# Longer lead of scan states ahead of the next group's attention units

A Trainium2 kernel in raw Bass, reviewed for correctness before it was run.

## The reference

~~~python
import numpy as np
import jax
import jax.numpy as jnp
def _softmax(x, axis=-1):
    return jax.nn.softmax(x, axis=axis)
def _gelu(x):
    return jax.nn.gelu(x, approximate=True)
def _silu(x):
    return jax.nn.silu(x)
def _sigmoid(x):
    return jax.nn.sigmoid(x)
def _layernorm(x, axis=-1, eps=1e-05):
    m = jnp.mean(x, axis=axis, keepdims=True)
    v = jnp.var(x, axis=axis, keepdims=True)
    return (x - m) / jnp.sqrt(v + eps)
def _scatter_add(tgt, idx, src, axis=0):
    return tgt.at[idx].add(src)
def _segment_sum(src, seg, n):
    return jax.ops.segment_sum(src, seg, n)
kernel_name = 'mk_perceiver_d1_seqx_r2_0f4abe'
def setup_inputs(seed: int=0):
    np.random.seed(seed)
    _w = jnp.asarray
    def _rec_inputs():
        import jax
        import jax.numpy as jnp
        _rk = jax.random.key(seed)
        x = 7.22e-05 + 1 * jax.random.normal(jax.random.fold_in(_rk, 1), (16, 64, 512), jnp.float32)
        _lenS = 64 - jax.random.randint(jax.random.fold_in(_rk, 7), (16,), 0, max(1, 64 // 4) + 1, jnp.int32)
        _lenS2 = 512 - jax.random.randint(jax.random.fold_in(_rk, 8), (16,), 0, max(1, 512 // 4) + 1, jnp.int32)
        _ctx_1024P = jax.random.normal(jax.random.fold_in(_rk, 11), (16, 16, 512), jnp.float32)
        _ctx_1024c = jax.random.dirichlet(jax.random.fold_in(_rk, 511), 0.3 * jnp.ones((16,), jnp.float32), (16, 512))
        _ctx_1024t = jnp.einsum('bsk,bkd->bsd', _ctx_1024c, _ctx_1024P)
        _ctx_1024t = _ctx_1024t * jax.lax.rsqrt(jnp.mean(jnp.square(_ctx_1024t)) + 1e-12) * 0.953939
        ctx_1024 = 4.13588e-05 + 0.999923 * (_ctx_1024t + 0.3 * jax.random.normal(jax.random.fold_in(_rk, 611), (16, 512, 512), jnp.float32))
        return (x, ctx_1024)
    x, ctx_1024 = _rec_inputs()
    def _L0_xattn_setup():
        import jax, jax.numpy as jnp
        import numpy as np
        H = 16
        DK = 64
        D_MODEL = 512
        key = jax.random.key(seed)
        ks = jax.random.split(key, 9)
        B, T, D = (4, 1024, D_MODEL)
        scale = 1.0 / np.sqrt(D)
        return {'Q': jax.random.normal(ks[0], (B, T, D), dtype=jnp.float32), 'K': jax.random.normal(ks[1], (B, T, D), dtype=jnp.float32), 'V': jax.random.normal(ks[2], (B, T, D), dtype=jnp.float32), 'Wq': jax.random.normal(ks[3], (D, D), dtype=jnp.float32) * scale, 'bq': jax.random.normal(ks[4], (D,), dtype=jnp.float32) * scale, 'Wk': jax.random.normal(ks[5], (D, D), dtype=jnp.float32) * scale, 'bk': jax.random.normal(ks[6], (D,), dtype=jnp.float32) * scale, 'Wv': jax.random.normal(ks[7], (D, D), dtype=jnp.float32) * scale, 'bv': jax.random.normal(ks[8], (D,), dtype=jnp.float32) * scale}
    _L0_xattn_all = _L0_xattn_setup()
    _L0_xattn_in = {k: v for k, v in _L0_xattn_all.items() if k in ('Wq', 'bq', 'Wk', 'bk', 'Wv', 'bv')}
    del _L0_xattn_all
    def _L0_attn_setup():
        import jax, jax.numpy as jnp
        import numpy as np
        D_MODEL = 512
        D_STATE = 16
        D_CONV = 4
        EXPAND = 2
        D_INNER = D_MODEL * EXPAND
        BATCH = 4
        SEQLEN = 2048
        def _selective_scan(xc, delta, A, B, C, D):
            batch, seqlen, d_inner = xc.shape
            d_state = A.shape[1]
            def step(h, inp):
                x_t, dt, B_t, C_t = inp
                A_disc = jnp.exp(dt[:, :, None] * A[None])
                h = A_disc * h + dt[:, :, None] * B_t[:, None, :] * x_t[:, :, None]
                y_t = jnp.einsum('bds,bs->bd', h, C_t) + D[None, :] * x_t
                return (h, y_t)
            h0 = jnp.zeros((batch, d_inner, d_state), xc.dtype)
            xs = (jnp.swapaxes(xc, 0, 1), jnp.swapaxes(delta, 0, 1), jnp.swapaxes(B, 0, 1), jnp.swapaxes(C, 0, 1))
            _, ys = jax.lax.scan(step, h0, xs)
            return jnp.swapaxes(ys, 0, 1)
        key = jax.random.key(seed)
        ks = jax.random.split(key, 10)
        s = 1.0 / np.sqrt(D_MODEL)
        si = 1.0 / np.sqrt(D_INNER)
        return {'x': jax.random.normal(ks[0], (BATCH, SEQLEN, D_MODEL), jnp.float32), 'x_proj_w': jax.random.normal(ks[1], (D_INNER, D_MODEL), jnp.float32) * s, 'dt_proj_w': jax.random.normal(ks[2], (D_INNER, D_MODEL), jnp.float32) * s, 'dt_proj_b': jax.random.normal(ks[3], (D_INNER,), jnp.float32) * 0.1, 'A_log': jax.random.normal(ks[4], (D_INNER, D_STATE), jnp.float32), 'D': jnp.ones((D_INNER,), jnp.float32), 'B_proj_w': jax.random.normal(ks[5], (D_STATE, D_MODEL), jnp.float32) * s, 'C_proj_w': jax.random.normal(ks[6], (D_STATE, D_MODEL), jnp.float32) * s, 'conv_w': jax.random.normal(ks[7], (D_INNER, 1, D_CONV), jnp.float32) * 0.5, 'conv_b': jax.random.normal(ks[8], (D_INNER,), jnp.float32) * 0.1, 'out_proj_w': jax.random.normal(ks[9], (D_MODEL, D_INNER), jnp.float32) * si}
    _L0_attn_all = _L0_attn_setup()
    _L0_attn_in = {k: v for k, v in _L0_attn_all.items() if k in ('x_proj_w', 'dt_proj_w', 'dt_proj_b', 'A_log', 'D', 'B_proj_w', 'C_proj_w', 'conv_w', 'conv_b', 'out_proj_w')}
    del _L0_attn_all
    def _L0_ffn_setup():
        import jax, jax.numpy as jnp
        import numpy as np
        TOP_K = 4
        N_GROUP = 4
        TOPK_GROUP = 2
        ROUTED_SCALING = 1.0
        def _route(x_flat, gate_weight, e_bias):
            T = x_flat.shape[0]
            E = gate_weight.shape[0]
            logits = jnp.einsum('th,eh->te', x_flat, gate_weight)
            scores = jax.nn.sigmoid(logits)
            scores_for_choice = scores + e_bias[None, :]
            grp = scores_for_choice.reshape(T, N_GROUP, E // N_GROUP)
            top2, _ = jax.lax.top_k(grp, 2)
            group_scores = top2.sum(axis=-1)
            _, group_idx = jax.lax.top_k(group_scores, TOPK_GROUP)
            group_mask = jax.nn.one_hot(group_idx, N_GROUP, dtype=scores.dtype).sum(axis=1)
            score_mask = jnp.repeat(group_mask, E // N_GROUP, axis=1)
            tmp_scores = jnp.where(score_mask > 0, scores_for_choice, 0.0)
            _, topk_idx = jax.lax.top_k(tmp_scores, TOP_K)
            topk_weight = jnp.take_along_axis(scores, topk_idx, axis=1)
            denom = topk_weight.sum(axis=-1, keepdims=True) + 1e-20
            topk_weight = topk_weight / denom * ROUTED_SCALING
            return (topk_idx, topk_weight)
        key = jax.random.key(seed)
        k1, k2, k3, k4, k5 = jax.random.split(key, 5)
        B, S, H, I, E = (1, 1024, 512, 256, 16)
        hidden_states = jax.random.normal(k1, (B, S, H), dtype=jnp.float32)
        gate_weight = jax.random.normal(k2, (E, H), dtype=jnp.float32) * (1.0 / np.sqrt(H))
        e_bias = jnp.zeros((E,), dtype=jnp.float32)
        gate_proj = jax.random.normal(k3, (E, I, H), dtype=jnp.float32) * 0.02
        up_proj = jax.random.normal(k4, (E, I, H), dtype=jnp.float32) * 0.02
        down_proj = jax.random.normal(k5, (E, H, I), dtype=jnp.float32) * 0.02
        return {'hidden_states': hidden_states, 'gate_weight': gate_weight, 'e_bias': e_bias, 'gate_proj': gate_proj, 'up_proj': up_proj, 'down_proj': down_proj}
    _L0_ffn_all = _L0_ffn_setup()
    _L0_ffn_in = {k: v for k, v in _L0_ffn_all.items() if k in ('gate_weight', 'e_bias', 'gate_proj', 'up_proj', 'down_proj')}
    del _L0_ffn_all
    return {'x': x, 'ctx_1024': ctx_1024, 'L0_xattn_Wq': _L0_xattn_in['Wq'], 'L0_xattn_bq': _L0_xattn_in['bq'], 'L0_xattn_Wk': _L0_xattn_in['Wk'], 'L0_xattn_bk': _L0_xattn_in['bk'], 'L0_xattn_Wv': _L0_xattn_in['Wv'], 'L0_xattn_bv': _L0_xattn_in['bv'], 'L0_attn_x_proj_w': _L0_attn_in['x_proj_w'], 'L0_attn_dt_proj_w': _L0_attn_in['dt_proj_w'], 'L0_attn_dt_proj_b': _L0_attn_in['dt_proj_b'], 'L0_attn_A_log': _L0_attn_in['A_log'], 'L0_attn_D': _L0_attn_in['D'], 'L0_attn_B_proj_w': _L0_attn_in['B_proj_w'], 'L0_attn_C_proj_w': _L0_attn_in['C_proj_w'], 'L0_attn_conv_w': _L0_attn_in['conv_w'], 'L0_attn_conv_b': _L0_attn_in['conv_b'], 'L0_attn_out_proj_w': _L0_attn_in['out_proj_w'], 'L0_ffn_gate_weight': _L0_ffn_in['gate_weight'], 'L0_ffn_e_bias': _L0_ffn_in['e_bias'], 'L0_ffn_gate_proj': _L0_ffn_in['gate_proj'], 'L0_ffn_up_proj': _L0_ffn_in['up_proj'], 'L0_ffn_down_proj': _L0_ffn_in['down_proj']}
def reference(x, ctx_1024, L0_xattn_Wq, L0_xattn_bq, L0_xattn_Wk, L0_xattn_bk, L0_xattn_Wv, L0_xattn_bv, L0_attn_x_proj_w, L0_attn_dt_proj_w, L0_attn_dt_proj_b, L0_attn_A_log, L0_attn_D, L0_attn_B_proj_w, L0_attn_C_proj_w, L0_attn_conv_w, L0_attn_conv_b, L0_attn_out_proj_w, L0_ffn_gate_weight, L0_ffn_e_bias, L0_ffn_gate_proj, L0_ffn_up_proj, L0_ffn_down_proj):
    import jax
    import jax.numpy as jnp
    def _L0_xattn_ref(Q, K, V, Wq, bq, Wk, bk, Wv, bv):
        import jax, jax.numpy as jnp
        import numpy as np
        H = 16
        DK = 64
        D_MODEL = 512
        B = Q.shape[0]
        def proj(x, W, b):
            y = jnp.einsum('btd,ed->bte', x, W) + b
            return y.reshape(B, -1, H, DK).transpose(0, 2, 1, 3)
        q = proj(Q, Wq, bq)
        k = proj(K, Wk, bk)
        v = proj(V, Wv, bv)
        scores = jnp.einsum('bhqd,bhkd->bhqk', q, k) / jnp.sqrt(jnp.float32(DK))
        attn = jax.nn.softmax(scores, axis=-1)
        out = jnp.einsum('bhqk,bhkd->bhqd', attn, v)
        return out.transpose(0, 2, 1, 3).reshape(B, -1, D_MODEL)
    def _L0_attn_ref(x, x_proj_w, dt_proj_w, dt_proj_b, A_log, D, B_proj_w, C_proj_w, conv_w, conv_b, out_proj_w):
        import jax, jax.numpy as jnp
        import numpy as np
        D_MODEL = 512
        D_STATE = 16
        D_CONV = 4
        EXPAND = 2
        D_INNER = D_MODEL * EXPAND
        BATCH = 4
        SEQLEN = 2048
        def _selective_scan(xc, delta, A, B, C, D):
            batch, seqlen, d_inner = xc.shape
            d_state = A.shape[1]
            def step(h, inp):
                x_t, dt, B_t, C_t = inp
                A_disc = jnp.exp(dt[:, :, None] * A[None])
                h = A_disc * h + dt[:, :, None] * B_t[:, None, :] * x_t[:, :, None]
                y_t = jnp.einsum('bds,bs->bd', h, C_t) + D[None, :] * x_t
                return (h, y_t)
            h0 = jnp.zeros((batch, d_inner, d_state), xc.dtype)
            xs = (jnp.swapaxes(xc, 0, 1), jnp.swapaxes(delta, 0, 1), jnp.swapaxes(B, 0, 1), jnp.swapaxes(C, 0, 1))
            _, ys = jax.lax.scan(step, h0, xs)
            return jnp.swapaxes(ys, 0, 1)
        seqlen = x.shape[1]
        x_inner = x @ x_proj_w.T
        xc = jax.lax.conv_general_dilated(jnp.swapaxes(x_inner, 1, 2), conv_w, window_strides=(1,), padding=[(D_CONV - 1, 0)], dimension_numbers=('NCH', 'OIH', 'NCH'), feature_group_count=D_INNER)
        xc = jnp.swapaxes(xc + conv_b[None, :, None], 1, 2)
        xc = jax.nn.silu(xc)
        B = x @ B_proj_w.T
        C = x @ C_proj_w.T
        delta = jax.nn.softplus(x @ dt_proj_w.T + dt_proj_b)
        A = -jnp.exp(A_log.astype(jnp.float32))
        y = _selective_scan(xc, delta, A, B, C, D)
        return y @ out_proj_w.T
    def _L0_ffn_ref(hidden_states, gate_weight, e_bias, gate_proj, up_proj, down_proj):
        import jax, jax.numpy as jnp
        import numpy as np
        TOP_K = 4
        N_GROUP = 4
        TOPK_GROUP = 2
        ROUTED_SCALING = 1.0
        def _route(x_flat, gate_weight, e_bias):
            T = x_flat.shape[0]
            E = gate_weight.shape[0]
            logits = jnp.einsum('th,eh->te', x_flat, gate_weight)
            scores = jax.nn.sigmoid(logits)
            scores_for_choice = scores + e_bias[None, :]
            grp = scores_for_choice.reshape(T, N_GROUP, E // N_GROUP)
            top2, _ = jax.lax.top_k(grp, 2)
            group_scores = top2.sum(axis=-1)
            _, group_idx = jax.lax.top_k(group_scores, TOPK_GROUP)
            group_mask = jax.nn.one_hot(group_idx, N_GROUP, dtype=scores.dtype).sum(axis=1)
            score_mask = jnp.repeat(group_mask, E // N_GROUP, axis=1)
            tmp_scores = jnp.where(score_mask > 0, scores_for_choice, 0.0)
            _, topk_idx = jax.lax.top_k(tmp_scores, TOP_K)
            topk_weight = jnp.take_along_axis(scores, topk_idx, axis=1)
            denom = topk_weight.sum(axis=-1, keepdims=True) + 1e-20
            topk_weight = topk_weight / denom * ROUTED_SCALING
            return (topk_idx, topk_weight)
        B, S, H = hidden_states.shape
        E = gate_proj.shape[0]
        x = hidden_states.reshape(-1, H).astype(jnp.float32)
        topk_idx, topk_weight = _route(x, gate_weight, e_bias)
        combine = (jax.nn.one_hot(topk_idx, E, dtype=x.dtype) * topk_weight[..., None]).sum(axis=1)
        g = jnp.einsum('th,eih->tei', x, gate_proj)
        u = jnp.einsum('th,eih->tei', x, up_proj)
        act = jax.nn.silu(g) * u
        expert_out = jnp.einsum('tei,ehi->teh', act, down_proj)
        y = jnp.einsum('teh,te->th', expert_out, combine)
        return y.reshape(B, S, H)
    x = x + _L0_xattn_ref(_layernorm(x, axis=-1), ctx_1024, ctx_1024, L0_xattn_Wq, L0_xattn_bq, L0_xattn_Wk, L0_xattn_bk, L0_xattn_Wv, L0_xattn_bv)
    x = x + _L0_attn_ref(_layernorm(x, axis=-1), L0_attn_x_proj_w, L0_attn_dt_proj_w, L0_attn_dt_proj_b, L0_attn_A_log, L0_attn_D, L0_attn_B_proj_w, L0_attn_C_proj_w, L0_attn_conv_w, L0_attn_conv_b, L0_attn_out_proj_w)
    x = x + _L0_ffn_ref(_layernorm(x, axis=-1), L0_ffn_gate_weight, L0_ffn_e_bias, L0_ffn_gate_proj, L0_ffn_up_proj, L0_ffn_down_proj)
    return x
_drawn_inputs = setup_inputs
def setup_inputs(seed=0):
    import zlib
    import numpy as np
    out = dict(_drawn_inputs(seed))
    spreads = {'L0_attn_D': (1.0, 0.2), 'L0_ffn_e_bias': (0.0, 0.8)}
    factors = {'L0_xattn_bq': 3.773,
     'L0_xattn_bk': 8.0,
     'L0_ffn_gate_weight': 8.0,
     'L0_ffn_gate_proj': 8.0,
     'L0_ffn_up_proj': 8.0,
     'L0_ffn_down_proj': 8.0}
    for name, (base, spread) in spreads.items():
        noise = np.random.default_rng([zlib.crc32(name.encode()), seed]).standard_normal(out[name].shape)
        drawn = base * np.exp(spread * noise) if base else spread * noise
        out[name] = jnp.asarray(drawn.astype(out[name].dtype))
    for name, factor in factors.items():
        out[name] = (out[name] * factor).astype(out[name].dtype)
    return out
~~~

## The kernel before

This version passed the check below.

Parts that the change does not touch are left out, as marked.

~~~python
from contextlib import ExitStack
import concourse.bass as bass
from concourse import mybir
ALU = mybir.AluOpType
ACT = mybir.ActivationFunctionType
F32 = mybir.dt.float32
F32R = mybir.dt.float32r
AX_X = mybir.AxisListType.X
P = 128
D = 512
DC = D // P
T = 64
NB = 16
S_CTX = 512
KEYS = S_CTX // 2
KC = KEYS // P
G = 4
GB = NB // G
GT = GB * T
NT = GT // P
NU = 2 * GB
TI = T // 2
H = 8
DH = D // H
Q = H * TI
QB = Q // P
DI = 1024
NBK = DI // P
NS = 16
SW = NBK * GT
TAPS = 4
E = 16
TOPK = 4
I = 256
IC = I // P
NG = 4
PIECES = 2
RAW = 5
CA = G - 1
JA = E * CA
JOBS = JA + E
SCAN_FROM = 4
SCAN_JOBS = 39
OUT_JOB = SCAN_FROM + SCAN_JOBS + 1
BK_PER_NORM = 512 // (NT * P)
EPS = 1e-5
RESET = 1e30
C_BQ = 0
C_BV = C_BQ + DC
C_DTB = C_BV + DC
C_CW = C_DTB + NBK
C_CB = C_CW + NBK * TAPS
C_D = C_CB + NBK
C_A = C_D + NBK
C_BK = C_A + NBK * NS
C_EB = C_BK + DC * H
C_T4 = C_EB + E
C_T16 = C_T4 + NG * NG
C_ID = C_T16 + E * E
C_END = C_ID + P
def job(j):
    return (j // CA, j // CA, j % CA) if j < JA else (E + j - JA, j - JA, G - 1)
def first_job(c):
    return c if c < CA else JA
def x_item(j):
    return j + 2 * min(j + 1, CA) + (2 if j >= JA else 0)
def y_item(j):
    return j + (1 if j >= OUT_JOB else 0)
def last_job(k):
    return CA * (k + 1) - 1 if k < E else JA + k - E
def splits(j):
    out = []
    for k in range(1, 2 * E):
        f = CA * k if k < E else JA + k - E
        at = (max(f - 4, -1), f - 3) if k <= E else (f - 2, f - 2)
        out += [(k, p) for p in range(PIECES) if at[p] == j]
    return out
SCAN_PARTS = 4
STATS_UNIT = 3
def scan_parts(j):
    return [(q // SCAN_PARTS, q % SCAN_PARTS) for q in range(SCAN_PARTS, NS * SCAN_PARTS)
            if SCAN_FROM + (q - SCAN_PARTS) * SCAN_JOBS // ((NS - 1) * SCAN_PARTS) == j]
def perceiver_block(nc, x, ctx_t, ctx_n, wq_t, wk, wv_t, xp_t, dt_t, bc_t, ow_t, gate_t,
                    eg_t, eu_t, ed_t, params, bc_dram, out):
    with ExitStack() as es:
        def sb(name, cols, dtype=F32, stack=es):
            return stack.enter_context(nc.sbuf_tensor(name, [P, cols], dtype))
        def sem(name):
            return es.enter_context(nc.semaphore(name))
        xs_ = sb("x_tokens", G * NT * D)
        xs = xs_[:, :].rearrange("p (n d) -> p n d", d=D)
        nrm_ = sb("normed", 2 * NT * D)
        nrm = nrm_[:, :].rearrange("p (n d) -> p n d", d=D)
        sb8 = nrm_[0:H, 0:NU * Q].rearrange("p (u h i) -> p u h i", u=NU, h=H)
        bcT = nrm_[0:2 * NS, 0:GT]
        comb_ = sb("comb", G * NT * E)
        xT_ = sb("normed_t", DC * GT)
        xT = xT_[:, :].rearrange("p (c t) -> p c t", c=DC)
        ow_ = sb("out_w", NBK * D)
        ow = ow_[:, :].rearrange("p (k d) -> p k d", k=NBK)
        dA_ = sb("decay", 2 * SW)
        dA = [dA_[:, s * SW:(s + 1) * SW] for s in range(2)]
        hs_ = sb("state", SW)
        acc_ = sb("y_acc", SW)
        acc = acc_[:, :].rearrange("p (k t) -> p k t", k=NBK)
        del_1 = sb("delta_odd", SW)
        u_1 = sb("u_odd", SW)
        bcs_ = sb("bc_bcast", 4 * GT)
        bcs = [bcs_[:, s * 2 * GT:(s + 1) * 2 * GT].rearrange("p (w t) -> p w t", w=2) for s in range(2)]
        par = sb("params", C_END)
        gwt_ = sb("gate_weights", DC * E)
        gwt = gwt_[:, :].rearrange("p (c n) -> p c n", c=DC)
        ident = par[:, C_ID:C_ID + P]
        lgs = [sb(f"route_logits_{c}", NT * E)[:, :] for c in range(G)]
        sc, sfc, gs = (sb(f"route_{n}", NT * E)[:, :] for n in ("score", "choice", "group"))
        st_ = sb("stats", 6 * G * NT)
        mv_ = sb("mean_var", 2 * NT)
        rstd = sb("rstd", NT)
        mv1_ = sb("mean_var_x", 2 * G * NT)
        rstd1 = sb("rstd_x", G * NT)
        nmax = sb("neg_max", 2 * QB)
        rsum = sb("row_sum", 2 * QB)
        ones8 = sb("ones", 1)
        epsc = sb("eps", 1)
        with ExitStack() as early:
            ctx_ = sb("ctx", 2 * (DC * KEYS + KC * D), stack=early)
            ctxT = [ctx_[:, s * 2048:s * 2048 + 1024].rearrange("p (c k) -> p c k", c=DC) for s in range(2)]
            ctxN = [ctx_[:, s * 2048 + 1024:s * 2048 + 2048].rearrange("p (j d) -> p j d", j=KC) for s in range(2)]
            w_ = sb("attn_weights", 3 * DC * D, stack=early)
            wq, wkt, wv = (w_[:, k * 2048:(k + 1) * 2048].rearrange("p (c d) -> p c d", c=DC) for k in range(3))
            pp_ = sb("probs", 4 * QB * KEYS, stack=early)
            prob = [pp_[:, s * 512:(s + 1) * 512].rearrange("p (b k) -> p b k", b=QB) for s in range(2)]
            probT = [pp_[:, 1024 + s * 512:1536 + s * 512].rearrange("p (j q) -> p j q", j=KC) for s in range(2)]
            qT_ = sb("q_t", DC * GT, stack=early)
            qT = qT_[:, :].rearrange("p (m t) -> p m t", m=DC)
            del_0 = sb("delta_even", SW, stack=early)
            u_0 = sb("u_even", SW, stack=early)
            XP = GB * (T + TAPS - 1)
            xi_ = sb("conv_in", 2 * 2 * XP, stack=early)
            xi = [xi_[:, s * 2 * XP:(s + 1) * 2 * XP].rearrange("p (k t) -> p k t", t=T + TAPS - 1) for s in range(2)]
            bcw_ = sb("bc_weights", DC * 2 * NS, stack=early)
            bcw = bcw_[:, :].rearrange("p (c n) -> p c n", c=DC)
            QT_ = sb("queries_ctx", NU * DC * Q, stack=early)
            QT = QT_[:, :].rearrange("p (u c q) -> p u c q", u=NU, c=DC)
            dtw = QT_[:, 0:4096].rearrange("p (c n) -> p c n", c=DC)
            xp = QT_[:, 4096:8192].rearrange("p (c n) -> p c n", c=DC)
            sp_tmp = QT_[:, 0:SW]
            th_tmp = QT_[:, SW:2 * SW]
        del_s = [del_0[:, :], del_1[:, :]]
        u_s = [u_0[:, :], u_1[:, :]]
        dlt, u = ([a.rearrange("p (k t) -> p k t", k=NBK) for a in v] for v in (del_s, u_s))
        raw = [sb(f"raw_w{q}", 1024)[:, :] for q in range(3)]
        def gate_up_slot(s):
            return [[sb(f"w_{n}{p}_{s}", 1024, F32R)[:, :].rearrange("p (c i) -> p c i", c=DC) for p in range(PIECES)]
                    for n in ("hi", "lo")]
        def input_slot(s):
            return [sb(f"x_{n}_{s}", DC * GT, F32R)[:, :] for n in ("hi", "lo")]
        def down_slot(s):
            return sb(f"w_down_{s}", IC * D)[:, :].rearrange("p (i d) -> p i d", i=IC)
        w_gu = [gate_up_slot(0)]
        xm = [input_slot(0), input_slot(1)]
        hid = [sb(f"hidden_{s}", IC * GT)[:, :] for s in range(2)]
        w_dn = [down_slot(0)]
        w_gu.append(gate_up_slot(1))
        xm.append(input_slot(2))
        w_dn.append(down_slot(1))
        raw += [sb(f"raw_w{q}", 1024)[:, :] for q in range(3, RAW)]
        rank_ = sb("rank_scratch", 2 * NT * E * E)
        rk1, rk2 = (rank_[:, k * NT * E * E:(k + 1) * NT * E * E] for k in range(2))
        bank = [es.enter_context(nc.psum_tensor(f"bank{i}", [P, 512], F32)) for i in range(8)]
        X = [(bank[0], bank[1]), (bank[2], bank[3])]
        Y = [(bank[4], bank[5]), (bank[6], bank[7])]
        par_in = sem("params_in")
        x_in = sem("x_in")
        xr_in = sem("x_rest_in")
        sw_in = sem("small_w_in")
        wq_in = sem("wq_in")
        wk_in = sem("wk_in")
        wv_in = sem("wv_in")
        ctxT_in = [sem(f"ctx_t_in{s}") for s in range(2)]
        ctxN_in = [sem(f"ctx_n_in{s}") for s in range(2)]
        dtw_in = sem("dt_w_in")
        xpw_in = sem("xp_w_in")
        ow_in = sem("out_w_in")
        raw_in = [sem(f"raw_w_in{q}") for q in range(RAW)]
        down_in = [sem(f"down_w_in{s}") for s in range(2)]
        bc_in = [sem(f"bc_in{s}") for s in range(2)]
        bc_out = sem("bc_written")
        out_done = sem("out_done")
        act_step = sem("act_step")
        dve_step = sem("dve_step")
        aexp = sem("a_exp")
        ones_rdy = sem("constants_ready")
        pad_rdy = sem("conv_pads_ready")
        var_rdy = sem("var_ready")
        std_rdy = sem("std_ready")
        nrm_rdy = sem("norm_ready")
        a_full = sem("bankA_full")
        a_free = sem("bankA_free")
        d_full = sem("bankD_full")
        d_free = sem("bankD_free")
        sb8_rdy = sem("qbk_ready")
        q_full = sem("ctx_queries_full")
        q_free = sem("ctx_queries_copied")
        s_full = sem("scores_full")
        nm_rdy = sem("neg_max_ready")
        p_exp = sem("probs_exp")
        sum_rdy = sem("sum_inverted")
        p_nrm = sem("probs_normed")
        t_full = sem("probsT_full")
        t_copied = sem("probsT_copied")
        x1_rdy = sem("attn_added")
        bc_rdy = sem("bc_ready")
        conv_done = sem("conv_done")
        sp_rdy = sem("softplus_ready")
        tanh_rdy = sem("tanh_ready")
        dl_rdy = sem("delta_ready")
        ys_rdy = sem("y_started")
        da_rdy = sem("decay_ready")
        scan_rd = sem("decay_read")
        step_done = sem("scan_step_done")
        w_hi_rdy = sem("w_hi_ready")
        w_rdy = sem("w_split")
        xt_rdy = sem("experts_x_t_ready")
        xm_rdy = sem("experts_x_split")
        lg_rdy = sem("logits_ready")
        x_full = sem("x_pair_full")
        x_free = sem("x_pair_free")
        th_rdy = sem("tanh_gate_ready")
        h_rdy = sem("hidden_ready")
        y_full = sem("y_pair_full")
        y_free = sem("y_pair_free")
        out_rdy = sem("out_ready")
        SOFT = 2
        TAIL = 2
        LEAD = 4
        NORM_A = DC // BK_PER_NORM
        QPAIRS = DC * DC // 2
        ATTN_A = DC + 2 * NU + DC
        PROJ_A = 1 + NBK
        GROUP_A = 2 * NORM_A + ATTN_A + PROJ_A
        CONV_JOBS = [NORM_A + ATTN_A + NORM_A + 1 + NBK // 2 + g * GROUP_A for g in range(G)]
        class Count:
            n = 0
        def ctx_read(n):
            return NORM_A + n // NU * GROUP_A + DC + 2 * (n % NU + 1)
        block = es.enter_context(nc.Block())
        @block.sync
        def _(sp):
            def load_ctx_t(n):
                if n < G * NU:
                    if n >= 2:
                        sp.wait_ge(s_full, n - 1)
                    sp.dma_start(ctxT[n % 2], ctx_t[n // 2, n % 2].rearrange("(c p) k -> p c k", p=P))\
                      .then_inc(ctxT_in[n % 2], 16)
            def load_ctx_n(n):
                if n < G * NU:
                    if n >= 2:
                        sp.wait_ge(a_full, ctx_read(n - 2))
                    rows = ctx_n[n // 2].rearrange("(j p two) d -> two p j d", p=P, two=2)
                    sp.dma_start(ctxN[n % 2], rows[n % 2]).then_inc(ctxN_in[n % 2], 16)
            def load_proj(g):
                sp.wait_ge(x1_rdy, g + 1)
                sp.dma_start(dtw, dt_t.rearrange("(c p) n -> p c n", p=P)).then_inc(dtw_in, 16)
                sp.dma_start(xp, xp_t.rearrange("(c p) n -> p c n", p=P)).then_inc(xpw_in, 16)
            def store_bc(g):
                sp.wait_ge(bc_rdy, g + 1)
                sp.dma_start(bc_dram[g], bcT).then_inc(bc_out, 16)
                sp.wait_ge(bc_out, 16 * (g + 1))
            def load_bc(k):
                if k >= 2:
                    sp.wait_ge(step_done, k - 1)
                src = bc_dram[k // NS].rearrange("(w s) t -> s w t", w=2)[k % NS]
                sp.dma_start(bcs[k % 2], src.unsqueeze(0).to_broadcast([P, 2, GT])).then_inc(bc_in[k % 2], 16)
            def load_raw(q):
                if q < 2 * E * PIECES:
                    if q >= RAW:
                        sp.wait_ge(w_rdy, q - RAW + 1)
                    elif q == 0:
                        sp.wait_ge(x1_rdy, G)
                    elif q == 3:
                        sp.wait_ge(ys_rdy, G)
                    w = (eg_t, eu_t)[q % 2][q // 2 % E]
                    sp.dma_start(raw[q % RAW].rearrange("p (c i) -> p c i", c=DC),
                                 w.rearrange("(c p) i -> p c i", p=P)).then_inc(raw_in[q % RAW], 16)
            def load_down(k):
                if k < 2 * E:
                    if k == 1:
                        sp.wait_ge(ys_rdy, G)
                    elif k >= 2:
                        sp.wait_ge(y_full, y_item(last_job(k - 2)) + 1)
                    sp.dma_start(w_dn[k % 2], ed_t[k % E].rearrange("(c p) d -> p c d", p=P)).then_inc(down_in[k % 2], 16)
            def store_out(first, end, ready):
                sp.wait_ge(out_rdy, ready)
                sp.dma_start(out[first * P:end * P].rearrange("(n p) d -> p n d", p=P), xs[:, first:end, :])\
                  .then_inc(out_done, 16)
            sp.dma_start(par[:, :], params).then_inc(par_in, 16)
            x_v = x.rearrange("(n p) d -> p n d", p=P)
            sp.dma_start(xs[:, 0:NT, :], x_v[:, 0:NT, :]).then_inc(x_in, 16)
            sp.dma_start(wq, wq_t.rearrange("(c p) e -> p c e", p=P)).then_inc(wq_in, 16)
            sp.dma_start(wkt, wk.rearrange("(c p) e -> p c e", p=P)).then_inc(wk_in, 16)
            load_ctx_t(0)
            load_ctx_t(1)
            load_ctx_n(0)
            sp.dma_start(wv, wv_t.rearrange("(c p) e -> p c e", p=P)).then_inc(wv_in, 16)
            sp.dma_start(xs[:, NT:, :], x_v[:, NT:, :]).then_inc(xr_in, 16)
            sp.dma_start(bcw, bc_t.rearrange("(c p) e -> p c e", p=P)).then_inc(sw_in, 16)
            sp.dma_start(gwt, gate_t.rearrange("(c p) e -> p c e", p=P)).then_inc(sw_in, 16)
            sp.dma_start(ow, ow_t.rearrange("(k p) d -> p k d", p=P)).then_inc(ow_in, 16)
            for n in range(1, NU + 1):
                load_ctx_t(n + 1)
                load_ctx_n(n)
            load_proj(0)
            store_bc(0)
            load_bc(0)
            load_bc(1)
            for g in range(G - 1):
                for s in range(LEAD):
                    load_bc(g * NS + s + 2)
                for k in range(NU):
                    n = (g + 1) * NU + k + 1
                    load_ctx_t(n + 1)
                    load_ctx_n(n)
                    load_bc(g * NS + LEAD + k + 2)
                for s in range(LEAD + NU + 2, LEAD + NU + TAIL + 2):
                    load_bc(g * NS + s)
                load_proj(g + 1)
                for s in range(LEAD + NU + TAIL + 2, NS):
                    load_bc(g * NS + s)
                if g + 1 == G - 1:
                    load_raw(0)
                    load_raw(1)
                    load_raw(2)
                    load_down(0)
                store_bc(g + 1)
                load_bc((g + 1) * NS)
                load_bc((g + 1) * NS + 1)
            for q in range(3, RAW + PIECES):
                load_raw(q)
            load_down(1)
            load_bc((G - 1) * NS + 2)
            for j in range(-1, JOBS):
                for k, p in splits(j):
                    load_raw(k * PIECES + p + RAW)
                if j >= 1 and last_job(job(j - 1)[0]) == j - 1:
                    load_down(job(j - 1)[0] + 2)
                for state, part in scan_parts(j):
                    if part == SCAN_PARTS - 1 and state + 2 < NS:
                        load_bc((G - 1) * NS + state + 2)
            store_out(0, CA * NT, 1)
            store_out(CA * NT, G * NT, 2)
            sp.wait_ge(out_done, 32)
        @block.tensor
        def _(pe):
            ja, jd, norms = Count(), Count(), Count()
            def job_a():
                if ja.n >= 2:
                    pe.wait_ge(a_free, ja.n - 1)
                ja.n += 1
                return bank[6 + (ja.n - 1) % 2]
            def job_d():
                if jd.n >= 2:
                    pe.wait_ge(d_free, jd.n - 1)
                jd.n += 1
                return bank[4 + (jd.n - 1) % 2]
            def norm_transposes(first, n):
                norms.n += 1
                pe.wait_ge(nrm_rdy, norms.n)
                for c0 in range(0, DC, BK_PER_NORM):
                    b = job_a()
                    for c in range(BK_PER_NORM):
                        for t in range(n):
                            mm = pe.transpose(b[:, (c * n + t) * P:(c * n + t + 1) * P],
                                              nrm[:, first + t, (c0 + c) * P:(c0 + c + 1) * P], ident)
                    mm.then_inc(a_full, 1)
            def attn_prep(g):
                if g == 0:
                    pe.wait_ge(wq_in, 16)
                pe.wait_ge(a_free, ja.n)
                for m in range(DC):
                    b = job_a()
                    for c in range(DC):
                        mm = pe.matmul(b[:, 0:GT], wq[:, c, m * P:(m + 1) * P], xT[:, c, :],
                                       start=(c == 0), stop=(c == DC - 1))
                    mm.then_inc(a_full, 1)
                pe.wait_ge(a_free, ja.n)
                b = job_d()
                for m in range(DC):
                    mm = pe.matmul(b[0:H, 0:GT], par[:, C_BK + m * H:C_BK + (m + 1) * H], qT[:, m, :],
                                   start=(m == 0), stop=(m == DC - 1))
                mm.then_inc(d_full, 1)
                if g == 0:
                    pe.wait_ge(wk_in, 16)
                for c in range(DC):
                    for mp in range(DC // 2):
                        n = g * QPAIRS + c * DC // 2 + mp
                        if n >= 2:
                            pe.wait_ge(q_free, n - 1)
                        pair = X[n % 2]
                        for k in range(2):
                            m = 2 * mp + k
                            for hh in range(2):
                                r = slice(hh * DH, (hh + 1) * DH)
                                mm = pe.matmul(pair[hh][:, k * GT:(k + 1) * GT], wkt[r, m, c * P:(c + 1) * P],
                                               qT[r, m, :], start=True, stop=True)
                        mm.then_inc(q_full, 1)
                pe.wait_ge(q_free, (g + 1) * QPAIRS)
                pe.wait_ge(sb8_rdy, g + 1)
            def scores(g, k):
                n = g * NU + k
                pe.wait_ge(ctxT_in[n % 2], 16 * (n // 2 + 1))
                if n >= 2:
                    pe.wait_ge(p_exp, n - 1)
                for qb in range(QB):
                    o = bank[n % 2][:, qb * KEYS:(qb + 1) * KEYS]
                    for c in range(DC):
                        pe.matmul(o, QT[:, k, c, qb * P:(qb + 1) * P], ctxT[n % 2][:, c, :], start=(c == 0), stop=False)
                    mm = pe.matmul(o, sb8[:, k, qb * 4:(qb + 1) * 4, :], ones8[0:H, :].to_broadcast([H, KEYS]),
                                   start=False, stop=True)
                mm.then_inc(s_full, 1)
            def probs_t(g, k):
                n = g * NU + k
                pe.wait_ge(p_nrm, n + 1)
                if n >= 2:
                    pe.wait_ge(t_copied, n - 1)
                for j in range(KC):
                    for qb in range(QB):
                        mm = pe.transpose(bank[2 + n % 2][:, j * Q + qb * P:j * Q + (qb + 1) * P],
                                          prob[n % 2][:, qb, j * P:(j + 1) * P], ident)
                mm.then_inc(t_full, 1)
            def weighted_ctx(g, k):
                n = g * NU + k
                pe.wait_ge(t_copied, n + 1)
                pe.wait_ge(ctxN_in[n % 2], 16 * (n // 2 + 1))
                for half in range(2):
                    b = job_a()
# ... lines 437 to 585 left out
        def _(act):
# ... lines 587 to 606 left out
            def attn_prep(g):
                for m in range(DC):
                    b = job_a()
                    o = qT[:, m, :].rearrange("p (b two i) -> p b i two", two=2, i=TI)
                    act.activation(o, b[:, 0:GT].rearrange("p (b i two) -> p b i two", two=2, i=TI), ACT.Identity,
                                   bias=par[:, C_BQ + m:C_BQ + m + 1], scale=DH ** -0.5).then_inc(a_free, 1)
                lead = list(range(2, LEAD + 2)) if g > 0 else []
                if len(lead) > DC:
                    scan_decay(g - 1, lead.pop(0))
# ... lines 616 to 712 left out
            def attention_units(g):
                for k in range(NU):
# ... lines 715 to 718 left out
                    if g > 0:
                        scan_decay(g - 1, LEAD + k + 2, 0, NBK // 2)
                    normalise(n)
                    if k >= 1:
                        keep_ctx(k - 1)
                    if g > 0:
                        scan_decay(g - 1, LEAD + k + 2, NBK // 2)
                    copy_probs(n)
                keep_ctx(NU - 1)
# ... lines 728 to 750 left out
            def projections(g):
                late = list(range(LEAD + NU + TAIL + 1, NS)) if g > 0 else []
                norm_std(NT)
                if g + 1 == G:
# ... lines 755 to 784 left out
            for g in range(G - 1):
# ... lines 786 to 789 left out
                attention_units(g + 1)
                for s in range(LEAD + NU + 2, LEAD + NU + TAIL + 1):
                    scan_decay(g, s)
                attn_end()
# ... lines 794 to 814 left out
        def _(dve):
# ... lines 816 to 1034 left out
            for g in range(G - 1):
                for s in range(LEAD):
                    if s == LEAD - 2:
                        key_bias(g + 1)
                    if s > 0:
                        scan_step(g, s)
                for k in range(NU):
                    n = (g + 1) * NU + k
                    neg_max(n)
                    scan_step(g, LEAD + k, n)
                for s in range(TAIL):
                    scan_step(g, LEAD + NU + s)
                add_tiles(g + 1)
                dve.nop().then_inc(x1_rdy, 1)
# ... lines 1049 to 1051 left out
                else:
                    prepare_norm(0)
                for s in range(LEAD + NU + TAIL, NS):
                    scan_step(g, s)
                for k in range(0, NBK, 2):
# ... lines 1057 to 1093 left out
def kernel(**inputs):
# ... lines 1095 to 1125 left out
    for name, v in data.items():
        v = np.ascontiguousarray(v)
        arrays[f"in_{name}"] = v
        args.append(nc.dram_tensor(f"in_{name}", v.shape, F32, kind="ExternalInput").ap())
    args.append(nc.dram_tensor("bc_scratch", (G, 2 * NS, GT), F32, kind="Internal").ap())
    args.append(nc.dram_tensor("out_0", (G * GT, D), F32, kind="ExternalOutput").ap())
# ... lines 1132 to 1135 left out
~~~

## The change

Each group's 16-state selective scan is overlapped with the next group's attention: `LEAD` states run during the query preparation, `NU` states beside the eight attention units, `TAIL` states after them, and the rest during the projections. The change raises the lead from four states to five, so one more state runs while TensorE prepares queries and one fewer is left for the projection phase. All engines derive their state ranges from the same constant, so the schedule should shift consistently.

~~~diff
--- before.py
+++ after.py
@@ -232,9 +232,9 @@
         y_free = sem("y_pair_free")
         out_rdy = sem("out_ready")
         SOFT = 2
         TAIL = 2
-        LEAD = 4
+        LEAD = 5
         NORM_A = DC // BK_PER_NORM
         QPAIRS = DC * DC // 2
         ATTN_A = DC + 2 * NU + DC
         PROJ_A = 1 + NBK
~~~

## The check

The check is the build for the chip, then a run in the instruction-level simulator with its race detector on. The run must end, and the outputs must be finite and agree with the reference within bounds. The ways it can end:

A. it passes
B. a data race: two accesses to the same memory (SBUF, PSUM or DRAM) that nothing orders, a PSUM bank conflict among them
C. a semaphore race: a wait that different increments can meet, or an increment or clear that is not ordered with a wait and can change what the wait sees
D. deadlock or hang: instructions wait on each other for ever, whether the build finds the cycle, the simulator stops, or the run times out
E. NaN or inf turns up in an output or on the way
F. wrong values: finite, but they differ from the reference by more than the check allows
G. a read of memory that was never written or still holds another tile's data, or an access out of bounds
H. the build refuses the kernel: no space, an operand or instruction that the hardware rules do not allow, or a check of the builder such as low-precision accumulation
I. the chip stops the program with an error

## The review, before the run

`LEAD` feeds three schedules that must agree state by state: DVE steps, ACT decays and SP broadcast loads. With `NU = 8`, `TAIL = 2` and `NS = 16`, `LEAD + NU + TAIL` goes from 14 to 15.

**DVE: safe.** The lead loop runs states 1 to 4, with state 0 issued elsewhere. The units run 5 to 12, the tail 13 and 14, and `range(LEAD + NU + TAIL, NS)` runs 15. Each state appears once. `key_bias` moves to before step 3. Its `d_full` comes from projections that ACT evacuates before any lead decay, so no cycle appears.

**ACT: safe in what is shown.** `lead` is [2..6]. `if len(lead) > DC` takes one up front and leaves four. The units do 7 to 14, and `range(LEAD + NU + 2, LEAD + NU + TAIL + 1)` gives 15. `late` becomes empty, which `projections(0)` already handles because it starts with an empty list.

**SP: least trust.** The loads run two states ahead.
- The lead loop loads 2 to 6 and the units load 7 to 14.
- `for s in range(LEAD + NU + 2, LEAD + NU + TAIL + 2)` is now `range(15, 17)`; before it was `range(14, 16)`.
- It therefore issues `load_bc(g * NS + 16)`, which is state 0 of the next group.
- The closing `range(LEAD + NU + TAIL + 2, NS)` is `range(17, 16)`. It is empty and removes nothing.
- After `store_bc(g + 1)` the program issues `load_bc((g + 1) * NS)` again, so the same index is loaded twice.

For g = 0 the extra load is k = 16. Its guard is `step_done >= 15`, which DVE tail step 14 meets before `x1_rdy`. It neither hangs nor overwrites `bcs[0]` under step 14. What follows is wrong in several ways:

1. **Unwritten source.** It reads `bc_dram[1]`, Internal DRAM that `store_bc(1)` has not written. Never-written memory is NaN in the simulator, so the load reads NaN.
2. **DRAM hazard.** `store_bc(1)` writes `bc_dram[1]` later. SP never waits for the extra load's `bc_in[0]`, and neither `x1_rdy` nor `bc_rdy` depends on it. The read and the later write have no semaphore order.
3. **SBUF hazard.** The proper load 16 writes `bcs[0]` again, and its guard, `step_done >= 15`, does not cover a step 16 that has already passed on the extra load. The Trainium skill's page "DMA: Bandwidth & Descriptors" says a shared queue does not order DMA writes and that a completion semaphore must.
4. **Semaphore count.** Loads 0, 2, …, 14 bring `bc_in[0]` to 128. The extra load makes 144, which is the natural threshold for load 16, and the proper load makes 160. The consumer's wait is in lines not shown. If it counts `16 * (k // 2 + 1)`, step 16 passes on the stale load. Step 18, waiting for 160, passes before load 18 lands. The surplus grows by 16 per group.

From state 18 on, the early waits would also give stale B and C rows.

**Other checks.**
- *Deadlock:* SP's guards are met in DVE order, and extra increments only release waits sooner.
- *Space and operands:* no tensor shape depends on `LEAD`, and index 48 (g = 2) stays inside `bc_dram[3]`.
- *PSUM:* `ATTN_A`, `PROJ_A` and `CONV_JOBS` do not use `LEAD`, so bank rotation is unchanged.
- *`dA` slots:* decay s still goes two ahead of step s.
- *Last group:* it uses `SCAN_FROM` and `scan_parts`, independent of `LEAD`, but inherits the shifted semaphore.

The version cannot be clean. The open question is which symptom is reported first. The unwritten read comes earliest in time, if a DMA copy of NaN is refused. Otherwise the first unordered pair is the extra load's read of `bc_dram[1]` against the `store_bc(1)` write.

Chances: A 2%, B 34%, C 21%, D 3%, E 14%, F 3%, G 21%, H 1%, I 1%.

Forecast: B.

## The result

The version produced NaN or inf.

~~~text
NonfiniteError: bc_scratch has 65536 nan elements, 100%
~~~

## The repair

A later version passed the same check. Against the failing version:

~~~diff
--- before.py
+++ after.py
@@ -226,19 +226,19 @@
         lg_rdy = sem("logits_ready")
         x_full = sem("x_pair_full")
         x_free = sem("x_pair_free")
         th_rdy = sem("tanh_gate_ready")
         h_rdy = sem("hidden_ready")
         y_full = sem("y_pair_full")
         y_free = sem("y_pair_free")
         out_rdy = sem("out_ready")
         SOFT = 2
-        TAIL = 2
+        TAIL = 1
         LEAD = 5
         NORM_A = DC // BK_PER_NORM
         QPAIRS = DC * DC // 2
         ATTN_A = DC + 2 * NU + DC
         PROJ_A = 1 + NBK
         GROUP_A = 2 * NORM_A + ATTN_A + PROJ_A
         CONV_JOBS = [NORM_A + ATTN_A + NORM_A + 1 + NBK // 2 + g * GROUP_A for g in range(G)]
         class Count:
             n = 0
~~~

## Why

`LEAD` became 5 while `NU = 2 * GB` = 8 and `TAIL = 2` stayed, so `LEAD + NU + TAIL` is 15 instead of 14. SP loads the broadcast rows two states ahead of DVE's steps, so its last tail index is one state further on than that sum. Group 0 has only `NS = 16` states, numbered 0 to 15.

The faulty lines are in SP's `for g in range(G - 1):` loop:

`for s in range(LEAD + NU + 2, LEAD + NU + TAIL + 2):`
`load_bc(g * NS + s)`

With `LEAD = 4` this was `range(14, 16)`: states 14 and 15. With `LEAD = 5` it is `range(15, 17)`: states 15 and 16. At g = 0 the second call is `load_bc(16)`, and `bc_dram[k // NS]` with k = 16 is `bc_dram[1]`. The closing `range(LEAD + NU + TAIL + 2, NS)` is `range(17, 16)`. It is empty, so it cannot take the surplus back.

In SP's order, `load_bc(16)` comes before `load_proj(1)`, and only after that does `store_bc(g + 1)` write `bc_dram[1]`. Its one guard is `sp.wait_ge(step_done, k - 1)`, which asks for 15 finished steps and says nothing about the store. DVE's tail runs states 13 and 14 before it signals `x1_rdy`, so the guard can be met while `bc_dram[1]` is still unwritten. The tensor is `Internal`, and `store_bc` is the only writer printed.

The message agrees in size. The whole of `bc_scratch` is (G, 2 * NS, GT) = 4 × 32 × 256 = 32768 elements, so 65536 cannot be a count of the tensor itself. One `load_bc` reads through `to_broadcast([P, 2, GT])`, which is 128 × 2 × 256 = 65536 elements. The count fits one broadcast load whose source was entirely NaN. Every load of group 0's own states comes after `sp.wait_ge(bc_out, 16 * (g + 1))` in `store_bc(0)`, so the first load that can find a wholly unwritten source is the extra one.

The repair sets `TAIL = 1` and keeps `LEAD = 5`, so the sum is 14 again.
- SP's tail range becomes `range(15, 16)`, state 15 only, and the closing range `range(16, 16)` is empty. Each state of the group is loaded once and none of the next group early.
- DVE's tail runs state 13, then `range(14, NS)` runs 14 and 15.
- ACT's `range(LEAD + NU + 2, LEAD + NU + TAIL + 1)` is `range(15, 15)`, empty, and `late` is again state 15.

This cures the fault rather than hiding it. The out-of-group load is no longer issued, and with it go the double write of `bcs[0]` and the surplus of 16 on `bc_in[0]`. The repair is that single line. It also shows that five lead states can pass: with `TAIL = 1`, `LEAD + NU + TAIL + 2` is 16, which does not exceed `NS`. Capping SP's tail range at `NS` would also drop the extra load (not run).

The evidence does not settle whether the race detector would have reported the unordered DRAM read and write or the `bc_in` wait, because the run stopped at the NaN. The consumer's wait on `bc_in` is in lines left out.

## On a chip

It could do harm: the extra load copies whatever DRAM holds into `bcs[0]`, and its surplus 16 on `bc_in[0]` could let a later wait pass before its rows have landed, giving wrong B and C rows. This rests on the code and on the Trainium skill's page "DMA: Bandwidth & Descriptors", which says that a semaphore shared by DMAs in flight can fill up early. The consumer's wait is not printed and no chip run is shown.

## The review in hindsight

The review named the cause and chose another letter. It found `range(15, 17)`, the extra `load_bc` of index 16, the unwritten `bc_dram[1]`, and wrote that never-written memory is NaN.

The weak step is the weighing at the end: "The unwritten read comes earliest in time, if a DMA copy of NaN is refused." It left that condition open and gave B 34%, G 21% and E 14%.

SP's program order favours the NaN. The extra `load_bc` stands before `load_proj(g + 1)` and `store_bc(g + 1)`, so it is issued before the second access of any pair in points 2 to 4. A race needs both accesses, while the NaN needs only the first. Its point 1 described the event that was reported, and should have led the forecast once the events were ranked by time.

The repair keeps `LEAD = 5` and passes, and the lead and unit ranges that the review traced for DVE and ACT are the same there. The tail ranges differ, and the failing run stopped at the NaN, so it does not test the finding that no deadlock follows.

## What to carry to other kernels

When a constant splits a fixed number of trips into phases, recompute every range that uses it, and look hardest at the engine that runs ahead. A prefetch at distance two leaves the valid range before the consumer does, and an empty closing range does not undo the overrun. When one fault has several symptoms, place them in program order: a load from memory not yet written can be reported before the race that needs a later second access. Compare the element count in a message with the shape of the access as well as that of the tensor.
